# A change to a kernel

A Trainium2 kernel in Tile for eight cores. Each change is traced through the code before it is run; then its result is given, and at the end why.

## The inputs

From the reference program:

~~~python
kernel_name = 'mk_flamingo_gated_d1_seqx_r4_b375f2'
~~~

The reference program's inputs, by name, type and shape, before any split over the cores:

~~~text
x: bfloat16 [4, 512, 512]
ctx_1024: bfloat16 [4, 512, 256]
g_xattn: bfloat16 [1]
g_ffn: bfloat16 [1]
L0_xattn_in_proj_w: bfloat16 [512, 256]
L0_xattn_conv_w: bfloat16 [512, 4]
L0_xattn_conv_b: bfloat16 [512]
L0_xattn_x_proj_w: bfloat16 [48, 512]
L0_xattn_dt_proj_w: bfloat16 [512, 16]
L0_xattn_dt_proj_b: bfloat16 [512]
L0_xattn_A_log: bfloat16 [512, 16]
L0_xattn_D: bfloat16 [512]
L0_ffn_W1: bfloat16 [7, 512, 512]
L0_ffn_Wg: bfloat16 [7, 512, 512]
L0_ffn_W2: bfloat16 [7, 512, 512]
L0_ffn_Ws1: bfloat16 [512, 512]
L0_ffn_Wsg: bfloat16 [512, 512]
L0_ffn_Ws2: bfloat16 [512, 512]
L0_ffn_gate_w: bfloat16 [512, 7]
L0_ffn_gate_b: bfloat16 [7]
L0_ffn_biases: bfloat16 [7]
~~~

## The kernel

This version passes the check below.

~~~python
import concourse.bass as bass
from concourse import mybir
from concourse.masks import make_identity
from concourse.kernels.custom_comms.mesh import tile_mesh_alltoall_device, tile_mesh_allgather_device
BF = mybir.dt.bfloat16
F32 = mybir.dt.float32
U32 = mybir.dt.uint32
I32 = mybir.dt.int32
ACT = mybir.ActivationFunctionType
ALU = mybir.AluOpType
AX = mybir.AxisListType
GROUPS = [list(range(8))]
B, L, DX, DM, NS, DR = 4, 512, 512, 256, 16, 16
NE = 7
CHUNKS = [(0, 256), (256, 256)]
NR = 4
def input_shard_spec():
    return {
        "ctx_1024": (("core_b", "hbm"), None, None),
        "L0_xattn_dt_proj_w": ("core_a", None),
        "L0_xattn_dt_proj_b": ("core_a",),
        "L0_xattn_A_log": ("core_a", None),
        "L0_xattn_D": ("core_a",),
    }
def kernel(tc, ins, outs):
    nc = tc.nc
    out = outs[0]
    V, S, G, T = nc.vector, nc.scalar, nc.gpsimd, nc.tensor
    from contextlib import ExitStack
    with ExitStack() as es:
        const = es.enter_context(tc.sbuf_pool(name="const", bufs=1))
        work = es.enter_context(tc.sbuf_pool(name="work", bufs=2))
        dram = es.enter_context(tc.tile_pool(name="dram", bufs=1, space=bass.MemoryType.DRAM))
        psm = es.enter_context(tc.psum_pool(name="psm", bufs=1))
        ssm_sb = tc.sbuf_pool(name="ssm_sb", bufs=1)
        sp = ssm_sb.__enter__()
        S.preload_act_table_set("exp_and_others")
        order = tc.manual_schedule()
        order.__enter__()
        ctx_sb = sp.tile([128, 4, DM], BF, name="ctx_sb", tag="cdl", bufs=1)
        w_sb = sp.tile([128, 2, 2, DM], BF, name="w_sb", tag="wsz", bufs=1)
        nc.sync.dma_start(out=w_sb[:], in_=ins["L0_xattn_in_proj_w"][:, :].rearrange("(h p t) d -> p h t d", h=2, t=2))
        S.dma_start(out=ctx_sb[:], in_=ins["ctx_1024"][0].rearrange("(t p) d -> p t d", p=128))
        cw_bf = sp.tile([128, 2, 2, 4], BF, name="cw_bf")
        nc.sync.dma_start(out=cw_bf[:], in_=ins["L0_xattn_conv_w"][:, :].rearrange("(h p t) k -> p h t k", h=2, t=2))
        xp_sb = sp.tile([48, 512], BF, name="xp_sb")
        S.dma_start(out=xp_sb[:], in_=ins["L0_xattn_x_proj_w"][:, :])
        cb_row = sp.tile([128, 512], BF, name="cb_row")
        G.memset(cb_row[:], 0.0)
        nc.sync.dma_start(out=cb_row[0:1, :], in_=ins["L0_xattn_conv_b"][:].unsqueeze(0))
        dtw_sb = sp.tile([128, 2, DR], BF, name="dtw_sb")
        S.dma_start(out=dtw_sb[:], in_=ins["L0_xattn_dt_proj_w"][:, :].rearrange("(p t) r -> p t r", t=2))
        dtwT = sp.tile([DR + 1, 128, 2], BF, name="dtwT")
        nc.sync.dma_start(out=dtwT[DR:DR + 1, :, :].rearrange("o p t -> o (p t)"), in_=ins["L0_xattn_dt_proj_b"][:].unsqueeze(0))
        alog = sp.tile([128, 2, NS], BF, name="alog")
        S.dma_start(out=alog[:], in_=ins["L0_xattn_A_log"][:, :].rearrange("(p t) r -> p t r", t=2))
        bias_bc = const.tile([128, 8], BF, name="bias_bc")
        V.memset(bias_bc[:], -1e30)
        ident = const.tile([128, 128], BF, name="ident")
        make_identity(nc, ident[:])
        pidx_i = const.tile([128, 1], I32, name="pidx_i")
        G.iota(pidx_i[:], pattern=[[0, 1]], base=0, channel_multiplier=1)
        pid = nc.sync.partition_id()
        half_v = nc.vector.partition_id() // 4
        G.dma_start(out=bias_bc[:, 0:NE], in_=ins["L0_ffn_biases"][:].unsqueeze(0).broadcast_to([128, NE]))
        g_bf = const.tile([128, 2], BF, name="g_bf")
        G.dma_start(out=g_bf[:, 0:1], in_=ins["g_xattn"][:].unsqueeze(0).broadcast_to([128, 1]))
        G.dma_start(out=g_bf[:, 1:2], in_=ins["g_ffn"][:].unsqueeze(0).broadcast_to([128, 1]))
        D_bf = sp.tile([128, 2], BF, name="D_bf")
        G.dma_start(out=D_bf[:], in_=ins["L0_xattn_D"][:].rearrange("(p t) -> p t", t=2))
        gb_col = const.tile([NE, 1], BF, name="gb_col")
        G.dma_start(out=gb_col[:], in_=ins["L0_ffn_gate_b"][:].unsqueeze(1))
        gw_sb = sp.tile([128, 4, NE], BF, name="gw_sb")
        G.dma_start(out=gw_sb[:], in_=ins["L0_ffn_gate_w"][:, :].rearrange("(k p) e -> p k e", p=128))
        xflat = ins["x"][:, :, :].rearrange("b l d -> (b l) d")
        z_sb = sp.tile([128, 2, 512], BF, name="z_sb")
        nc.sync.dma_start(out=z_sb[:], in_=xflat[bass.ds((pid % 4) * 512 + (pid // 4) * 256, 256), :].rearrange("(p t) d -> p t d", t=2))
        xt_sb = []
        for c, (l0, Lc) in enumerate(CHUNKS):
            n = Lc // 8
            xt = const.tile([4 * n, 512], BF, name=f"xt{c}")
            for b in range(4):
                nc.sync.dma_start(out=xt[b * n:(b + 1) * n, :], in_=ins["x"][b, bass.ds(l0 + pid * n, n), :])
            xt_sb.append(xt)
        w1s, wgs, w2s = [None] * 8, [None] * 8, [None] * 8
        def load_slot(s, srcs, pool=None, **kw):
            for lst, nm, src in zip((w1s, wgs, w2s), ("w1", "wg", "w2"), srcs):
                t = (pool or const).tile([128, 4, 512], BF, name=f"{nm}_{s}")
                nc.sync.dma_start(out=t[:], in_=src, **kw)
                lst[s] = t
        def load_routed(s, pool=None, **kw):
            e = nc.sync.value_load(bidx[0:1, s:s + 1], min_val=0, max_val=NE - 1)
            load_slot(s, [ins[k][bass.ds(e, 1), :, :].rearrange("o (k p) h -> p (o k) h", p=128) for k in ("L0_ffn_W1", "L0_ffn_Wg", "L0_ffn_W2")], pool, **kw)
        def load_all_weights():
            load_slot(7, [ins[k][:, :].rearrange("(k p) h -> p k h", p=128) for k in ("L0_ffn_Ws1", "L0_ffn_Wsg", "L0_ffn_Ws2")])
            for s in range(NR):
                load_routed(s)
        ssm_ps = tc.psum_pool(name="ssm_ps", bufs=1)
        sps = ssm_ps.__enter__()
        def misc(shape, name, dt=F32, bufs=2):
            return psm.tile(shape, dt, name=name, tag="misc", bufs=bufs)
        mhalf = const.tile([128, 1], F32, name="mhalf")
        V.memset(mhalf[:], -0.5)
        halves = sp.tile([128, 256], BF, name="halves")
        G.memset(halves[:], 0.5)
        xpad = sp.tile([128, 4, 3 + 512], BF, name="xpad")
        V.memset(xpad[:, :, 0:3], 0.0)
        pidx = const.tile([128, 1], F32, name="pidx")
        V.tensor_copy(pidx[:], pidx_i[:])
        I4 = sp.tile([128, 128, 4], BF, name="I4")
        V.tensor_copy(I4[:], ident[:].unsqueeze(2).broadcast_to([128, 128, 4]))
        I16 = sp.tile([128, 128, NS], BF, name="I16")
        G.tensor_copy(I16[:], ident[:].unsqueeze(2).broadcast_to([128, 128, NS]))
        dtlo = []
        for c, (l0, Lc) in enumerate(CHUNKS):
            dl = sp.tile([DR + 1, Lc], BF, name=f"dtlo{c}")
            G.memset(dl[:], 1.0)
            dtlo.append(dl)
        dA_bufs = []
        for i in range(5):
            d = sp.tile([128, 4, 256], F32, name=f"dA{i}")
            G.memset(d[:, :, 0:1], 0.0)
            dA_bufs.append(d)
        diagD = sp.tile([128, 2, 128], BF, name="diagD")
        Dv = sp.tile([128, 2], F32, name="Dv")
        G.tensor_copy(Dv[:], D_bf[:])
        for t in range(2):
            G.tensor_scalar(diagD[:, t, :], ident[:], Dv[:, t:t + 1], None, op0=ALU.mult)
        warm = sp.tile([128, 128], BF, name="warm")
        V.memset(warm[:], 0.0)
        wps = misc([128, 128], "wps")
        for i in range(20):
            T.matmul(wps[:], warm[:], warm[:], start=True, stop=True)
        V.tensor_scalar(cw_bf[:], cw_bf[:], 0.5, None, op0=ALU.mult)
        diagcw = sp.tile([128, 4, 128, 4], BF, name="diagcw", tag="diag", bufs=1)
        def mk_diag(e):
            V.tensor_tensor(diagcw[:, e], I4[:], cw_bf[:, e // 2, e % 2, :].unsqueeze(1).broadcast_to([128, 128, 4]), op=ALU.mult)
        mk_diag(0)
        WT = sp.tile([128, 2, 4, 128], BF, name="WT")
        ctxT = sp.tile([128, 2, 512], BF, name="ctxT")
        for dk in range(2):
            pt = sps.tile([128, 4, 128], BF, name="ptw", tag="dbu", bufs=2)
            for e in range(4):
                T.transpose(pt[:, e, :], w_sb[:, e // 2, e % 2, dk * 128:(dk + 1) * 128], ident[:])
            (S.copy if dk else V.tensor_copy)(WT[:, dk], pt[:])
        for hl_ in range(2):
            pt = misc([128, 2, 2, 128], "pt", BF)
            for q in range(2):
                lt = hl_ * 2 + q
                for dk in range(2):
                    T.transpose(pt[:, dk, q, :], ctx_sb[:, lt, dk * 128:(dk + 1) * 128], ident[:])
            (S.copy if hl_ else V.tensor_copy)(ctxT[:, :, hl_ * 256:hl_ * 256 + 256], pt[:].rearrange("p a b c -> p a (b c)"))
        u = [sp.tile([128, 4, Lc], BF, name=f"u{c}") for c, (l0, Lc) in enumerate(CHUNKS)]
        xips = {}
        def in_proj_mm(c, ep, **kw):
            l0, Lc = CHUNKS[c]
            xp2 = sps.tile([128, 2, Lc], F32, name="xip", **(kw or dict(tag="dbu", bufs=2)))
            for q in range(2):
                for dk in range(2):
                    T.matmul(xp2[:, q, :], WT[:, dk, ep * 2 + q, :], ctxT[:, dk, l0:l0 + Lc], start=(dk == 0), stop=(dk == 1))
            xips[c, ep] = xp2
        def in_proj_ev(c, ep, cp):
            l0, Lc = CHUNKS[c]
            cp(xpad[:, ep * 2:ep * 2 + 2, 3 + l0:3 + l0 + Lc], xips[c, ep][:])
        zst, zrs = [], []
        def z_stats(t):
            st = work.tile([128, 6], F32, name="st")
            V.bn_stats(st[:], z_sb[:, t, :])
            zst.append(st)
        def z_rstd():
            mvs, ves = [], []
            for t in range(2):
                mvs.append(work.tile([128, 2], F32, name="mv"))
                ves.append(work.tile([128, 1], F32, name="zve"))
            for t in range(2):
                V.bn_aggr(mvs[t][:], zst[t][:])
            V.max(bsort[:], bias_bc[:])
            for t in range(2):
                V.tensor_scalar(ves[t][:], mvs[t][:, 1:2], 1e-5, None, op0=ALU.add)
            for t in range(2):
                rs = work.tile([128, 1], F32, name="rs")
                G.tensor_tensor(rs[:], ves[t][:], mhalf[:], op=ALU.pow)
                zrs.append((mvs[t], rs))
            V.max_index(bidx[:], bsort[:], bias_bc[:])
            V.tensor_scalar(thr[:], bsort[:, 2:3], -1.001, None, op0=ALU.add)
            V.tensor_copy(bidx_f[:], bidx[:])
            V.tensor_scalar(cand[:], bsort[:], thr[:], 0.0, op0=ALU.is_ge, op1=ALU.add, accum_out=nact_f[:])
            V.tensor_scalar(sel8[:], bidx_f[0:8, :], pidx[0:8, :], None, op0=ALU.is_equal)
            V.tensor_copy(nact_i[:], nact_f[:])
        xcs = {}
        def conv_mm(c, ep):
            l0, Lc = CHUNKS[c]
            xc = misc([128, 2, Lc], "xc")
            for q in range(2):
                e = ep * 2 + q
                for k in range(4):
                    T.matmul(xc[:, q, :], diagcw[:, e, :, k], xpad[:, e, l0 + k:l0 + k + Lc], start=(k == 0), stop=False)
                T.matmul(xc[:, q, :], cb_row[:, bass.ds((e // 2) * 256 + e % 2, 128, step=2)], halves[:, 0:Lc], start=False, stop=True)
            xcs[c, ep] = xc
        def conv_th(c, ep):
            xc = xcs[c, ep]
            th = work.tile([128, 2, CHUNKS[c][1]], BF, name="th")
            S.activation(th[:], xc[:], ACT.Tanh)
            xcs[c, ep] = xc, th
        def conv_u(c, ep):
            xc, th = xcs[c, ep]
            V.scalar_tensor_tensor(u[c][:, ep * 2:ep * 2 + 2, :], th[:], 1.0, xc[:], op0=ALU.add, op1=ALU.mult)
        for ep in range(2):
            in_proj_mm(0, ep)
            in_proj_ev(0, ep, S.copy if ep else V.tensor_copy)
        xpT = sp.tile([128, 4, 48], BF, name="xpT")
        xq = sps.tile([128, 4, 48], BF, name="xq", tag="y", bufs=1)
        for e in range(4):
            T.transpose(xq[:, e, :], xp_sb[:, bass.ds((e // 2) * 256 + e % 2, 128, step=2)], ident[0:48, 0:48])
        mk_diag(1)
        conv_mm(0, 0)
        An = sp.tile([128, 2, NS], F32, name="An")
        S.activation(An[:], alog[:], ACT.Exp)
        tg = const.tile([128, 2], F32, name="tg")
        S.activation(tg[:], g_bf[:], ACT.Tanh)
        conv_th(0, 0)
        mk_diag(2)
        mk_diag(3)
        conv_mm(0, 1)
        conv_th(0, 1)
        S.preload_act_table_set("natural_log_exp_and_others")
        V.tensor_copy(xpT[:], xq[:])
        dq = sps.tile([DR, 2, 128], BF, name="dq", tag="y", bufs=1)
        for t in range(2):
            T.transpose(dq[:, t, :], dtw_sb[:, t, :], ident[:])
        in_proj_mm(1, 0)
        in_proj_ev(1, 0, S.copy)
        z_stats(0)
        conv_u(0, 0)
        V.tensor_copy(dtwT[0:DR, :, :].rearrange("r p t -> r t p"), dq[:])
        in_proj_mm(1, 1, tag="y", bufs=1)
        z_stats(1)
        conv_u(0, 1)
        bsort = const.tile([128, 8], BF, name="bsort")
        bidx = const.tile([128, 8], U32, name="bidx")
        thr = const.tile([128, 1], F32, name="thr")
        cand = const.tile([128, 8], F32, name="cand")
        nact_f = const.tile([128, 1], F32, name="nact_f")
        nact_i = const.tile([128, 1], I32, name="nact_i")
        bidx_f = const.tile([128, 8], F32, name="bidx_f")
        sel8 = const.tile([8, 8], BF, name="sel8")
        uo, cbc, BT = [], [], []
        a0 = {}
        xds, bts = {}, {}
        def xproj_mm(c):
            l0, Lc = CHUNKS[c]
            xd = misc([48, Lc], "xd")
            for e in range(4):
                T.matmul(xd[:], xpT[:, e, :], u[c][:, e, :], start=(e == 0), stop=(e == 3))
            nq = Lc // 128
            bt = misc([128, nq, NS], "bt")
            for q in range(nq):
                for e in range(4):
                    T.matmul(bt[:, q, :], u[c][:, e, q * 128:(q + 1) * 128], xpT[:, e, 16:32], start=(e == 0), stop=(e == 3))
            xds[c], bts[c] = xd, bt
        def xproj_dtlo(c):
            (S.copy if c else V.tensor_copy)(dtlo[c][0:DR, :], xds[c][0:DR, :])
        crows = []
        def load_c(c, i):
            Lc = CHUNKS[c][1]
            cb_t = sp.tile([128, NS // 2, Lc], BF, name=f"cbc{c}_{i}", tag=f"cbc{(2 * c + i) % 3}", bufs=1)
            nc.sync.dma_start(out=cb_t[:], in_=crows[c][i * 8:(i + 1) * 8, :].unsqueeze(0).broadcast_to([128, NS // 2, Lc]))
            cbc[c].append(cb_t)
        def xproj_bc(c):
            l0, Lc = CHUNKS[c]
            nq = Lc // 128
            bt_sb = sp.tile([128, nq, NS], BF, name=f"BT{c}")
            S.copy(bt_sb[:], bts[c][:])
            BT.append(bt_sb)
            crow = sp.tile([48, Lc], BF, name=f"crow{c}")
            S.copy(crow[32:48, :], xds[c][32:48, :])
            crow_d = dram.tile([NS, Lc], BF, name=f"crow_d{c}")
            nc.sync.dma_start(out=crow_d[:], in_=crow[32:48, :])
            crows.append(crow_d)
            cbc.append([])
            for i in range(2 if c == 0 else 1):
                load_c(c, i)
        def own_u(c):
            o = sp.tile([128, 2, CHUNKS[c][1]], BF, name=f"uo{c}")
            V.tensor_copy(o[:], u[c][:, bass.ds(half_v * 2, 2), :])
            uo.append(o)
        delta, du, duT, dps, xms = [], [], [], [], []
        def dt_mm(c):
            l0, Lc = CHUNKS[c]
            dp = misc([128, 2, Lc], "dp")
            dps.append(dp)
            for t in range(2):
                T.matmul(dp[:, t, :], dtwT[:, :, t], dtlo[c][:], start=True, stop=True)
        def dt_clamp(c):
            l0, Lc = CHUNKS[c]
            xm = sp.tile([128, 2, Lc], F32, name=f"delta{c}", **(dict(tag="cdl", bufs=1) if c else {}))
            xms.append(xm)
            delta.append(xm)
            du.append(sp.tile([128, 2, Lc], BF, name=f"du{c}"))
            duT.append(sp.tile([128, Lc // 128, 2, 128], BF, name=f"duT{c}"))
        def soft_act(c):
            for t in range(2):
                S.activation(xms[c][:, t, :], dps[c][:, t, :], ACT.Abs)
                S.activation(xms[c][:, t, :], xms[c][:, t, :], ACT.Exp, scale=-1.0)
                S.activation(xms[c][:, t, :], xms[c][:, t, :], ACT.Ln, bias=1.0)
        def soft_max(c, t):
            V.scalar_tensor_tensor(delta[c][:, t, :], dps[c][:, t, :], 0.0, xms[c][:, t, :], op0=ALU.max, op1=ALU.add)
        def mk_du(c, t, eng):
            eng.tensor_tensor(du[c][:, t, :], delta[c][:, t, :], uo[c][:, t, :], op=ALU.mult)
        tps_ = {}
        def duT_mm(c, t):
            nq = CHUNKS[c][1] // 128
            tp = misc([128, nq, 128], "tp", BF)
            for q in range(nq):
                T.transpose(tp[:, q, :], du[c][:, t, q * 128:(q + 1) * 128], ident[:])
            tps_[c, t] = tp
        def duT_ev(c, t, cp):
            cp(duT[c][:, :, t, :], tps_[c, t][:])
        def mk_a0(c):
            for t in range(2):
                a = sp.tile([128, NS], BF, name=f"a0_{c}_{t}")
                S.activation(a[:], An[:, t, :], ACT.Exp, scale=delta[c][:, t, 0:1])
                a0[c, t] = a
        db = []
        def alloc_db(c):
            db.append([sp.tile([128, 128, NS], BF, name=f"db{c}_{q}", **(dict(tag="diag", bufs=1) if (c, q) == (1, 0) else {})) for q in range(CHUNKS[c][1] // 128)])
        alloc_db(0)
        def mk_db(c, q, n0, n1, eng):
            eng.tensor_tensor(db[c][q][:, :, n0:n1], I16[:, :, n0:n1], BT[c][:, q, n0:n1].unsqueeze(1).broadcast_to([128, 128, n1 - n0]), op=ALU.mult)
        xproj_mm(0)
        V.tensor_scalar(An[:], An[:], -1.0, None, op0=ALU.mult)
        tgh = const.tile([128, 2], F32, name="tgh")
        V.tensor_scalar(tgh[:], tg[:], 0.5, None, op0=ALU.mult)
        xproj_dtlo(0)
        dt_mm(0)
        xproj_bc(0)
        own_u(0)
        dt_clamp(0)
        z_rstd()
        for g in range(4):
            mk_db(0, 1, 4 * g, 4 * g + 4, G)
        mk_db(0, 0, 0, 4, V)
        soft_act(0)
        soft_max(0, 0)
        mk_du(0, 0, V)
        duT_mm(0, 0)
        soft_max(0, 1)
        duT_ev(0, 0, V.tensor_copy)
        mk_du(0, 1, V)
        sz = sp.tile([128, 2, 512], BF, name="sz", tag="wsz", bufs=1)
        zns, zts = [], []
        znb = []
        def sz_nb(t):
            mv, rs = zrs[t]
            nb = work.tile([128, 1], F32, name="nb")
            V.scalar_tensor_tensor(nb[:], mv[:, 0:1], -1.0, rs[:], op0=ALU.mult, op1=ALU.mult)
            znb.append(nb)
        def sz_norm(t):
            mv, rs = zrs[t]
            nb = znb[t]
            zn = work.tile([128, 512], BF, name="zn")
            S.activation(zn[:], z_sb[:, t, :], ACT.Identity, scale=rs[:], bias=nb[:])
            zns.append(zn)
        def sz_th(t):
            zt = work.tile([128, 512], BF, name="zt")
            S.activation(zt[:], zns[t][:], ACT.Tanh, scale=0.5)
            zts.append(zt)
        def sz_mul(t):
            V.scalar_tensor_tensor(sz[:, t, :], zts[t][:], 1.0, zns[t][:], op0=ALU.add, op1=ALU.mult)
        gwp = const.tile([128, 4, NE], BF, name="gwp")
        def make_gate():
            gq = misc([NE, 4, 128], "gq", BF)
            for kt in range(4):
                T.transpose(gq[:, kt, :], gw_sb[:, kt, :], ident[:])
            gT = sp.tile([NE, 4, 128], BF, name="gT")
            S.copy(gT[:], gq[:])
            gp = misc([128, 4, NE], "gp")
            for kt in range(4):
                T.matmul(gp[:, kt, :], gT[:, kt, :], sel8[0:NE, 0:NE], start=True, stop=True)
            S.copy(gwp[:], gp[:])
        a0h = {}
        GN = 4
        NG = NS // GN
        groups = [(c, t, g) for c in range(len(CHUNKS)) for t in range(2) for g in range(NG)]
        dAs, pbs, hs, hcs, ys, sends, recvs = {}, {}, {}, {}, {}, {}, {}
        def mk_dA(i):
            c, t, g = groups[i]
            Lc = CHUNKS[c][1]
            dA = dA_bufs[i % 5]
            for j in range(GN):
                S.activation(dA[:, j, 1:Lc], delta[c][:, t, 1:Lc], ACT.Exp, scale=An[:, t, g * GN + j:g * GN + j + 1])
            dAs[i] = dA
        def mk_dBu(i):
            c, t, g = groups[i]
            Lc = CHUNKS[c][1]
            nq, per_bank = Lc // 128, 512 // Lc
            pb = sps.tile([128, GN, Lc], F32, name="pb", tag="dbu", bufs=2)
            for j in range(GN // per_bank):
                n0 = g * GN + j * per_bank
                js = slice(j * per_bank, (j + 1) * per_bank)
                for q in range(nq):
                    T.matmul(pb[:, js, q * 128:(q + 1) * 128], duT[c][:, q, t, :], db[c][q][:, :, n0:n0 + per_bank].rearrange("p l n -> p n l"),
                             start=(q == 0), stop=(q == nq - 1 and not c), skip_group_check=True)
                if c:
                    T.matmul(pb[:, js, 0:1], ident[:], a0h[c, t][:, n0:n0 + per_bank].unsqueeze(2), start=False, stop=True, skip_group_check=True)
            pbs[i] = pb
        def scan(i):
            c, t, g = groups[i]
            h = sp.tile([128, GN, CHUNKS[c][1]], BF, name="h", bufs=4)
            for js in (slice(0, 2), slice(2, 4)) if i == len(groups) - 1 else (slice(0, 4),):
                V.tensor_tensor_scan(h[:, js].rearrange("p a b -> p (a b)"), dAs[i][:, js].rearrange("p a b -> p (a b)"),
                                     pbs[i][:, js].rearrange("p a b -> p (a b)"), 0.0, op0=ALU.mult, op1=ALU.add)
            hs[i] = h
        def mk_hc(i):
            c, t, g = groups[i]
            gs = slice(g * GN, (g + 1) * GN)
            hc = sp.tile([128, GN, CHUNKS[c][1]], BF, name="hc", bufs=3)
            last = i == len(groups) - 1
            for js in (slice(0, 2), slice(2, 4)) if last else (slice(0, 4),):
                eng = V if t == 1 and g == NG - 1 and not (last and js.start == 0) else G
                o = (g * GN) % 8
                eng.tensor_tensor(hc[:, js], hs[i][:, js], cbc[c][g * GN // 8][:, o + js.start:o + js.stop, :], op=ALU.mult)
            hcs[i] = hc
        hls = {}
        def keep_last(i):
            c, t, g = groups[i]
            if g == 0:
                hls[c, t] = sp.tile([128, NS], BF, name=f"hl{c}_{t}")
            G.tensor_copy(hls[c, t][:, g * GN:(g + 1) * GN], hs[i][:, :, CHUNKS[c][1] - 1])
        def carry(c, t):
            a0h[c + 1, t] = const.tile([128, NS], BF, name=f"a0h{c}_{t}")
            G.tensor_tensor(a0h[c + 1, t][:], a0[c + 1, t][:], hls[c, t][:], op=ALU.mult)
        def mk_y(i):
            c, t, g = groups[i]
            Lc = CHUNKS[c][1]
            if g == 0:
                if t == 0:
                    ys[c] = sps.tile([128, 2, Lc], F32, name="y", tag="y", bufs=1)
                T.matmul(ys[c][:, t, :], diagD[:, t, :], uo[c][:, t, :], start=True, stop=False, skip_group_check=True)
            for j in range(GN):
                T.matmul(ys[c][:, t, :], ident[:], hcs[i][:, j, :], start=False, stop=(g == NG - 1 and j == GN - 1), skip_group_check=True)
        def mk_send(c, t):
            l0, Lc = CHUNKS[c]
            if t == 0:
                sends[c] = const.tile([128, 8, 2, Lc // 8], BF, name=f"send{c}")
            V.scalar_tensor_tensor(sends[c][:, :, t, :], ys[c][:, t, :].rearrange("p (s l) -> p s l", s=8), tgh[:, 0:1],
                                   sz[:, t, l0:l0 + Lc].rearrange("p (s l) -> p s l", s=8), op0=ALU.mult, op1=ALU.mult)
        def a2a(c):
            recvs[c] = const.tile([128, 2, 8, CHUNKS[c][1] // 8], BF, name=f"recv{c}")
            tile_mesh_alltoall_device(tc, recvs[c][:], sends[c][:], "R p S t f -> S p t R f", replica_groups=GROUPS)
        x1s, xnT, wbc, outp = {}, {}, {}, {}
        def route_steps(c):
            l0, Lc = CHUNKS[c]
            n = Lc // 8
            tk = 4 * n
            st_ = {}
            def r0():
                xp_ = misc([tk, 512], "x1p")
                T.matmul(xp_[:], ident[0:tk, 0:tk], xt_sb[c][:], start=True, stop=False, skip_group_check=True)
                for kt in range(4):
                    T.matmul(xp_[:, bass.ds((kt // 2) * 256 + kt % 2, 128, step=2)], recvs[c][:, kt % 2, (kt // 2) * 4:(kt // 2) * 4 + 4, :].rearrange("p b l -> p (b l)"), ident[:], start=False, stop=(kt == 3), skip_group_check=True)
                st_["xp"] = xp_
                pe = work.tile([tk, 8], F32, name="pe")
                G.memset(pe[:], 0.0)
                st_["pe"] = pe
            def x1_ev():
                x1 = const.tile([tk, 512], F32, name=f"x1{c}")
                S.copy(x1[:], st_["xp"][:])
                x1s[c] = x1
            def bn(src, nm_=True):
                st = work.tile([tk, 6], F32, name="st2")
                V.bn_stats(st[:], src[:])
                mv = work.tile([tk, 2], F32, name="mv2")
                V.bn_aggr(mv[:], st[:])
                ve = work.tile([tk, 1], F32, name="ve")
                V.tensor_scalar(ve[:], mv[:, 1:2], 1e-5, None, op0=ALU.add)
                nm = work.tile([tk, 1], F32, name="nm")
                if nm_:
                    V.tensor_scalar(nm[:], mv[:, 0:1], -1.0, None, op0=ALU.mult)
                r = work.tile([tk, 1], F32, name="r")
                G.tensor_tensor(r[:], ve[:], mhalf[0:tk, 0:1], op=ALU.pow)
                st_["mv"], st_["r"], st_["nm"] = mv, r, nm
            def r1():
                bn(st_["xp"])
                nb = work.tile([tk, 1], F32, name="nb2")
                G.tensor_tensor(nb[:], st_["nm"][:], st_["r"][:], op=ALU.mult)
                st_["nb"] = nb
            def r1p():
                bn(st_["xp"], False)
            def xr_act():
                xr = work.tile([tk, 512], BF, name="xr")
                S.activation(xr[:], st_["xp"][:], ACT.Identity, scale=st_["r"][:], bias=st_["nb"][:])
                st_["xr"] = xr
            def xr_dve():
                xr = work.tile([tk, 512], BF, name="xr")
                V.tensor_scalar(xr[:], x1s[c][:], st_["mv"][:, 0:1], st_["r"][:], op0=ALU.subtract, op1=ALU.mult)
                st_["xr"] = xr
            def tr(filler=None):
                xnp = misc([128, 4, tk], "xnp", BF)
                for kt in range(4):
                    T.transpose(xnp[:, kt, :], st_["xr"][:, kt * 128:(kt + 1) * 128], ident[0:tk, 0:tk])
                xn = const.tile([128, 4, tk], BF, name=f"xnT{c}")
                if c:
                    S.copy(xn[:, 0:2], xnp[:, 0:2])
                    V.tensor_copy(xn[:, 2:4], xnp[:, 2:4])
                else:
                    S.copy(xn[:], xnp[:])
                xnT[c] = xn
                if filler:
                    filler()
                lg = misc([tk, NE], "lg")
                for kt in range(4):
                    T.matmul(lg[:], xn[:, kt, :], gwp[:, kt, :], start=(kt == 0), stop=False)
                T.matmul(lg[:], gb_col[:].broadcast_to([NE, tk]), sel8[0:NE, 0:NE], start=False, stop=True)
                st_["lg"] = lg
                xw = const.tile([128, 4, tk], BF, name=f"xw{c}7", bufs=1)
                S.activation(xw[:], xnp[:], ACT.Copy, scale=tgh[:, 1:2])
                xws[c, 7] = xw
            def mx():
                mx = work.tile([tk, 1], F32, name="mx")
                V.tensor_reduce(mx[:], st_["lg"][:], axis=AX.X, op=ALU.max, negate=True)
                st_["mx"] = mx
            def ex():
                ps_ = work.tile([tk, 1], F32, name="psx")
                S.activation(st_["pe"][:, 0:NE], st_["lg"][:], ACT.Exp, bias=st_["mx"][:], accum_out=ps_[:])
                st_["ps"] = ps_
            def r6():
                pe = st_["pe"]
                rp = work.tile([tk, 1], F32, name="rp")
                V.reciprocal(rp[:], st_["ps"][:])
                bi = work.tile([tk, 8], F32, name="bi")
                V.scalar_tensor_tensor(bi[:], pe[:], rp[:], bsort[0:tk, :], op0=ALU.mult, op1=ALU.add)
                b8 = work.tile([tk, 8], F32, name="b8")
                V.max(b8[:], bi[:])
                wm = work.tile([tk, 8], F32, name="wm")
                ws = work.tile([tk, 1], F32, name="ws")
                V.scalar_tensor_tensor(wm[:], bi[:], b8[:, 2:3], pe[:], op0=ALU.is_ge, op1=ALU.mult, accum_out=ws[:])
                V.reciprocal(ws[:], ws[:])
                wf = work.tile([tk, 8], BF, name="wf")
                V.tensor_scalar(wf[:], wm[:], ws[:], tgh[0:tk, 1:2], op0=ALU.mult, op1=ALU.mult)
                st_["wf"] = wf
            def wb():
                wf = st_["wf"]
                wb = const.tile([128, 8, tk], BF, name=f"wbc{c}")
                if c:
                    wd = sps.tile([128, 2, 4, tk], F32, name="wbp", tag="dbu", bufs=2)
                for q in (0, 1):
                    wbp = wd[:, q] if c else misc([128, 4, tk], "wbp")[:]
                    for j in range(4 - q):
                        s = q * 4 + j
                        T.matmul(wbp[:, j, :], wf[:, s:s + 1].broadcast_to([tk, 128]), ident[0:tk, 0:tk], start=True, stop=True)
                    if q == 0:
                        S.copy(wb[:, 0:1, :], wbp[:, 0:1, :])
                        S.copy(wb[:, 1:4, :], wbp[:, 1:4, :])
                    else:
                        S.copy(wb[:, 4:7, :], wbp[:, 0:3, :])
                wbc[c] = wb
            return dict(x1_ev=x1_ev, r0=r0, r1=r1, r1p=r1p, xr_act=xr_act, xr_dve=xr_dve, tr=tr, mx=mx, ex=ex, r6=r6, wb=wb)
        xws, hpss, ths, hids = {}, {}, {}, {}
        def ex_xw(c, s, eng):
            tk = CHUNKS[c][1] // 2
            xw = const.tile([128, 4, tk], BF, name="xw", tag="xw", bufs=3)
            eng.tensor_tensor(xw[:], xnT[c][:], wbc[c][:, s, :].unsqueeze(1).broadcast_to([128, 4, tk]), op=ALU.mult)
            xws[c, s] = xw
        def ex_mm(c, s, i=None):
            tk = CHUNKS[c][1] // 2
            if not i:
                if (c, s) in ((0, 7), (0, 0), (0, 1), (0, 2), (1, 7), (1, NR - 1)):
                    hpss[c, s] = [misc([128, 4, tk], f"hps_{q}")[:] for q in range(2)]
                else:
                    hp = sps.tile([128, 2, 4, tk], F32, name="hps", tag="dbu", bufs=2)
                    hpss[c, s] = [hp[:, q] for q in range(2)]
            hps = hpss[c, s]
            for i_ in ((0, 1) if i is None else (i,)):
                w, xx = ((w1s, xnT[c]), (wgs, xws.get((c, s))))[i_]
                for ht in range(4):
                    for kt in range(4):
                        T.matmul(hps[i_][:, ht, :], w[s][:, kt, ht * 128:(ht + 1) * 128], xx[:, kt, :], start=(kt == 0), stop=(kt == 3))
        def ex_act(c, s):
            tk = CHUNKS[c][1] // 2
            th = const.tile([128, 4, tk], BF, name="eth", **(dict(tag="eth17", bufs=1) if (c, s) == (1, 7) else dict(tag="eth", bufs=2)))
            S.activation(th[:], hpss[c, s][0], ACT.Tanh, scale=0.5)
            ths[c, s] = th
        def ex_dve(c, s):
            tk = CHUNKS[c][1] // 2
            sl = const.tile([128, 4, tk], BF, name="esl", tag="esl", bufs=2)
            V.scalar_tensor_tensor(sl[:], ths[c, s][:], 1.0, hpss[c, s][0], op0=ALU.add, op1=ALU.mult)
            hid = const.tile([128, 4, tk], BF, name="hid", tag="hid", bufs=3)
            V.tensor_tensor(hid[:], sl[:], hpss[c, s][1], op=ALU.mult)
            hids[c, s] = hid
        def ex_w2(c, s, first):
            if first:
                tk = CHUNKS[c][1] // 2
                if c == 0:
                    outp[c] = psm.tile([tk, 512], F32, name=f"outp{c}", tag=f"outp{c}", bufs=1)
                else:
                    outp[c] = sps.tile([tk, 512], F32, name=f"outp{c}", tag="y", bufs=1)
            for ht in range(4):
                T.matmul(outp[c][:], hids[c, s][:, ht, :], w2s[s][:, ht, :], start=(first and ht == 0), stop=False, skip_group_check=True)
        def ex_w2_cols(c, s):
            for q in range(2):
                for ht in range(4):
                    T.matmul(outp[c][:, q * 256:(q + 1) * 256], hids[c, s][:, ht, :], w2s[s][:, ht, q * 256:(q + 1) * 256], start=False, stop=False, skip_group_check=True)
        def finish(c, tail):
            l0, Lc = CHUNKS[c]
            n = Lc // 8
            tk = 4 * n
            for q in range(2):
                qs = slice(q * 256, (q + 1) * 256)
                ob = tail.tile([tk, 256], BF, name=f"ob{c}_{q}")
                V.tensor_tensor(ob[:], outp[c][:, qs], x1s[c][:, qs], op=ALU.add)
                ev = tail.tile([tk, 8, 256], BF, name=f"every{c}_{q}")
                tile_mesh_allgather_device(tc, ev[:], ob[:], "R p f -> S p R f", replica_groups=GROUPS)
                for b in range(4):
                    eng = nc.scalar if b % 2 == 0 and c else nc.sync
                    eng.dma_start(out=out[b, l0:l0 + Lc, qs].rearrange("(r j) d -> j r d", r=8), in_=ev[b * n:(b + 1) * n])
        R0, R1 = route_steps(0), route_steps(1)
        L0 = [7] + list(range(NR))
        ln_set, exp_set = "natural_log_exp_and_others", "exp_and_others"
        early = {
            -1: [lambda: duT_mm(0, 1), lambda: duT_ev(0, 1, S.copy)],
            0: [lambda: in_proj_ev(1, 1, S.copy), lambda: conv_mm(1, 0), lambda: S.preload_act_table_set(exp_set), lambda: conv_th(1, 0)],
            1: [lambda: conv_mm(1, 1), lambda: conv_th(1, 1), lambda: S.preload_act_table_set(ln_set)],
            3: [lambda: xproj_mm(1), lambda: xproj_dtlo(1), lambda: xproj_bc(1), lambda: dt_mm(1), lambda: dt_clamp(1), lambda: soft_act(1)],
            4: [lambda: S.preload_act_table_set(exp_set), lambda: sz_norm(0)],
            5: [lambda: mk_a0(1), lambda: sz_norm(1)],
            6: [lambda: duT_mm(1, 0), lambda: duT_mm(1, 1), lambda: duT_ev(1, 0, S.copy), lambda: duT_ev(1, 1, S.copy), lambda: sz_th(0)],
            7: [lambda: sz_th(1)],
            8: [make_gate],
            11: [R0["xr_act"], R0["x1_ev"], R0["tr"]],
            12: [R0["mx"], R0["ex"], lambda: ex_mm(0, 7), lambda: ex_act(0, 7)],
            13: [R0["wb"], lambda: ex_xw(0, 0, V), lambda: ex_xw(0, 1, G), lambda: ex_mm(0, 0, 0), lambda: ex_act(0, 0), lambda: ex_w2(0, 7, True), lambda: ex_mm(0, 0, 1)],
            14: [lambda: ex_mm(0, 1), lambda: ex_act(0, 1), lambda: ex_xw(0, 2, G)],
            15: [lambda: ex_mm(0, 2), lambda: ex_act(0, 2), lambda: ex_xw(0, 3, G)],
        }
        first = {10: [R0["r0"]]}
        pre_hc = {10: [R0["r1"]]}
        late = {
            -1: [lambda: mk_db(0, 0, 4, 8, V)],
            0: [lambda: mk_db(0, 0, 8, 16, V), lambda: sz_nb(0), lambda: sz_nb(1), load_all_weights],
            1: [lambda: conv_u(1, 0)],
            2: [lambda: conv_u(1, 1)],
            3: [lambda: own_u(1)],
            4: [lambda: alloc_db(1), lambda: mk_db(1, 1, 0, 8, V), lambda: soft_max(1, 0), lambda: mk_du(1, 0, G), lambda: mk_db(1, 0, 0, 8, V), lambda: soft_max(1, 1), lambda: mk_du(1, 1, G)],
            6: [lambda: mk_db(1, 0, 8, 16, V), lambda: load_c(1, 1), lambda: carry(0, 0)],
            7: [lambda: mk_db(1, 1, 8, 16, V), lambda: sz_mul(0)],
            8: [lambda: carry(0, 1)],
            12: [R0["r6"], lambda: ex_dve(0, 7)],
            13: [lambda: ex_dve(0, 0)],
            14: [lambda: ex_dve(0, 1)],
        }
        LA, LB = 3, 1
        n_g = len(groups)
        nA = 0
        def y_send(k):
            mk_y(k)
        def send(k):
            c, t, g = groups[k]
            if g == NG - 1:
                if t == 0 and c:
                    mk_send(c, 0)
                if t == 1:
                    if c == 0:
                        sz_mul(1)
                    for q in (0, 1) if c == 0 else (1,):
                        mk_send(c, q)
                    a2a(c)
        ny = 0
        for i in range(-LA, n_g):
            if i + LB >= 0 and i + LB < n_g:
                mk_dBu(i + LB)
            if i >= 0:
                scan(i)
            for f in first.get(i, ()):
                f()
            done = []
            while ny < n_g and (ny <= i - 2 or (ny == i - 1 and ny in hcs and groups[ny][1:] == (1, NG - 1))):
                mk_y(ny)
                done.append(ny)
                ny += 1
            for f in early.get(i, ()):
                f()
            while nA < n_g and nA <= i + LA and groups[nA][0] < len(delta) and (groups[nA][0] == 0 or i >= 5):
                mk_dA(nA)
                nA += 1
            for f in pre_hc.get(i, ()):
                f()
            if i >= 0:
                mk_hc(i)
                if groups[i][0] + 1 < len(CHUNKS):
                    keep_last(i)
            for k in done:
                send(k)
            for f in late.get(i, ()):
                f()
        mk_y(n_g - 2)
        ex_w2(0, 0, False)
        mk_y(n_g - 1)
        send(n_g - 1)
        ex_dve(0, 2)
        ex_mm(0, 3)
        ex_act(0, 3)
        ex_w2(0, 1, False)
        R1["r0"]()
        ex_dve(0, 3)
        R1["r1p"]()
        R1["x1_ev"]()
        ex_w2(0, 2, False)
        R1["xr_dve"]()
        R1["tr"](lambda: ex_w2(0, 3, False))
        R1["mx"]()
        R1["ex"]()
        ex_mm(1, 7, 0)
        ex_act(1, 7)
        R1["r6"]()
        ex_mm(1, 7, 1)
        order.__exit__(None, None, None)
        nact = nc.values_load(nact_i[0:1, 0:1], min_val=3, max_val=7)
        ssm_sb.__exit__(None, None, None)
        def optional(c, s):
            if s >= NE:
                return
            with tc.If(nact > s):
                ex_xw(c, s, V)
                ex_mm(c, s)
                ex_act(c, s)
                ex_dve(c, s)
                ex_w2(c, s, False)
                optional(c, s + 1)
        with tc.sbuf_pool(name="tail_sb", bufs=1) as tail:
            nact_s = nc.sync.value_load(nact_i[0:1, 0:1], min_val=3, max_val=7)
            for s in range(NR, NE):
                load_routed(s, tail, cond=nact_s > s, bounds_check="skip_entire_dma")
            optional(0, NR)
            with tc.manual_schedule():
                R1["wb"]()
                ex_dve(1, 7)
                ex_xw(1, 0, V)
                ex_xw(1, 1, V)
                finish(0, tail)
                for j, s in enumerate(L0):
                    if j:
                        ex_mm(1, s)
                        ex_act(1, s)
                        ex_w2(1, L0[j - 1], j == 1)
                        ex_dve(1, s)
                    if 0 < j and j + 2 < len(L0):
                        ex_xw(1, L0[j + 2], V)
                ex_w2_cols(1, L0[-1])
            optional(1, NR)
            finish(1, tail)
        ssm_ps.__exit__(None, None, None)
~~~

## The check

Each version is built for the chip and then run in the instruction-level simulator with its race detector on. The run must end, and the outputs must be finite and agree with the reference within bounds. A version can fail by a data race, a semaphore race, a deadlock, NaN or inf, wrong values, a read of memory that it has not written, or a refusal by the build. The simulator fills memory that was never written with NaN and refuses most reads of bytes that still belong to an earlier tile. Tile gives a tile its slot at its first write; tiles of one tag take their slots in the order in which the code first writes them, while other ready work may be reordered; a deadlock over slots is found when the kernel is built.

## Change 1, to the kernel above

~~~diff
--- before.py
+++ after.py
@@ -167,6 +167,14 @@
             st = work.tile([128, 6], F32, name="st")
             V.bn_stats(st[:], z_sb[:, t, :])
             zst.append(st)
+        def bias_order():
+            V.max(bsort[:], bias_bc[:])
+            V.max_index(bidx[:], bsort[:], bias_bc[:])
+            V.tensor_scalar(thr[:], bsort[:, 2:3], -1.001, None, op0=ALU.add)
+            V.tensor_copy(bidx_f[:], bidx[:])
+            V.tensor_scalar(cand[:], bsort[:], thr[:], 0.0, op0=ALU.is_ge, op1=ALU.add, accum_out=nact_f[:])
+            V.tensor_scalar(sel8[:], bidx_f[0:8, :], pidx[0:8, :], None, op0=ALU.is_equal)
+            V.tensor_copy(nact_i[:], nact_f[:])
         def z_rstd():
             mvs, ves = [], []
             for t in range(2):
@@ -174,19 +182,12 @@
                 ves.append(work.tile([128, 1], F32, name="zve"))
             for t in range(2):
                 V.bn_aggr(mvs[t][:], zst[t][:])
-            V.max(bsort[:], bias_bc[:])
             for t in range(2):
                 V.tensor_scalar(ves[t][:], mvs[t][:, 1:2], 1e-5, None, op0=ALU.add)
             for t in range(2):
                 rs = work.tile([128, 1], F32, name="rs")
                 G.tensor_tensor(rs[:], ves[t][:], mhalf[:], op=ALU.pow)
                 zrs.append((mvs[t], rs))
-            V.max_index(bidx[:], bsort[:], bias_bc[:])
-            V.tensor_scalar(thr[:], bsort[:, 2:3], -1.001, None, op0=ALU.add)
-            V.tensor_copy(bidx_f[:], bidx[:])
-            V.tensor_scalar(cand[:], bsort[:], thr[:], 0.0, op0=ALU.is_ge, op1=ALU.add, accum_out=nact_f[:])
-            V.tensor_scalar(sel8[:], bidx_f[0:8, :], pidx[0:8, :], None, op0=ALU.is_equal)
-            V.tensor_copy(nact_i[:], nact_f[:])
         xcs = {}
         def conv_mm(c, ep):
             l0, Lc = CHUNKS[c]
@@ -234,7 +235,6 @@
         conv_u(0, 0)
         V.tensor_copy(dtwT[0:DR, :, :].rearrange("r p t -> r t p"), dq[:])
         in_proj_mm(1, 1, tag="y", bufs=1)
-        z_stats(1)
         conv_u(0, 1)
         bsort = const.tile([128, 8], BF, name="bsort")
         bidx = const.tile([128, 8], U32, name="bidx")
@@ -287,10 +287,10 @@
         delta, du, duT, dps, xms = [], [], [], [], []
         def dt_mm(c):
             l0, Lc = CHUNKS[c]
-            dp = misc([128, 2, Lc], "dp")
+            dp = [misc([128, Lc], f"dp{t}") for t in range(2)]
             dps.append(dp)
             for t in range(2):
-                T.matmul(dp[:, t, :], dtwT[:, :, t], dtlo[c][:], start=True, stop=True)
+                T.matmul(dp[t][:], dtwT[:, :, t], dtlo[c][:], start=True, stop=True)
         def dt_clamp(c):
             l0, Lc = CHUNKS[c]
             xm = sp.tile([128, 2, Lc], F32, name=f"delta{c}", **(dict(tag="cdl", bufs=1) if c else {}))
@@ -300,11 +300,11 @@
             duT.append(sp.tile([128, Lc // 128, 2, 128], BF, name=f"duT{c}"))
         def soft_act(c):
             for t in range(2):
-                S.activation(xms[c][:, t, :], dps[c][:, t, :], ACT.Abs)
+                S.activation(xms[c][:, t, :], dps[c][t][:], ACT.Abs)
                 S.activation(xms[c][:, t, :], xms[c][:, t, :], ACT.Exp, scale=-1.0)
                 S.activation(xms[c][:, t, :], xms[c][:, t, :], ACT.Ln, bias=1.0)
         def soft_max(c, t):
-            V.scalar_tensor_tensor(delta[c][:, t, :], dps[c][:, t, :], 0.0, xms[c][:, t, :], op0=ALU.max, op1=ALU.add)
+            V.scalar_tensor_tensor(delta[c][:, t, :], dps[c][t][:], 0.0, xms[c][:, t, :], op0=ALU.max, op1=ALU.add)
         def mk_du(c, t, eng):
             eng.tensor_tensor(du[c][:, t, :], delta[c][:, t, :], uo[c][:, t, :], op=ALU.mult)
         tps_ = {}
@@ -336,10 +336,11 @@
         xproj_bc(0)
         own_u(0)
         dt_clamp(0)
-        z_rstd()
+        bias_order()
         for g in range(4):
             mk_db(0, 1, 4 * g, 4 * g + 4, G)
         mk_db(0, 0, 0, 4, V)
+        z_stats(1)
         soft_act(0)
         soft_max(0, 0)
         mk_du(0, 0, V)
@@ -565,7 +566,7 @@
         def ex_mm(c, s, i=None):
             tk = CHUNKS[c][1] // 2
             if not i:
-                if (c, s) in ((0, 7), (0, 0), (0, 1), (0, 2), (1, 7), (1, NR - 1)):
+                if (c, s) in ((0, 7), (0, 0), (0, 1), (1, 7), (1, NR - 1)):
                     hpss[c, s] = [misc([128, 4, tk], f"hps_{q}")[:] for q in range(2)]
                 else:
                     hp = sps.tile([128, 2, 4, tk], F32, name="hps", tag="dbu", bufs=2)
@@ -594,26 +595,37 @@
                 if c == 0:
                     outp[c] = psm.tile([tk, 512], F32, name=f"outp{c}", tag=f"outp{c}", bufs=1)
                 else:
-                    outp[c] = sps.tile([tk, 512], F32, name=f"outp{c}", tag="y", bufs=1)
+                    outp[c] = [psm.tile([tk, 512], F32, name="outp1a", tag="outp0", bufs=1)[:, 0:256], sps.tile([tk, 512], F32, name="outp1b", tag="y", bufs=1)[:, 0:256]]
+            if c:
+                for ht in range(4):
+                    for q in range(2):
+                        T.matmul(outp[c][q], hids[c, s][:, ht, :], w2s[s][:, ht, q * 256:(q + 1) * 256], start=(first and ht == 0), stop=False, skip_group_check=True)
+                return
             for ht in range(4):
                 T.matmul(outp[c][:], hids[c, s][:, ht, :], w2s[s][:, ht, :], start=(first and ht == 0), stop=False, skip_group_check=True)
         def ex_w2_cols(c, s):
             for q in range(2):
                 for ht in range(4):
-                    T.matmul(outp[c][:, q * 256:(q + 1) * 256], hids[c, s][:, ht, :], w2s[s][:, ht, q * 256:(q + 1) * 256], start=False, stop=False, skip_group_check=True)
+                    T.matmul(outp[c][q], hids[c, s][:, ht, :], w2s[s][:, ht, q * 256:(q + 1) * 256], start=False, stop=False, skip_group_check=True)
         def finish(c, tail):
             l0, Lc = CHUNKS[c]
             n = Lc // 8
             tk = 4 * n
+            obs, evs = [], []
             for q in range(2):
                 qs = slice(q * 256, (q + 1) * 256)
                 ob = tail.tile([tk, 256], BF, name=f"ob{c}_{q}")
-                V.tensor_tensor(ob[:], outp[c][:, qs], x1s[c][:, qs], op=ALU.add)
-                ev = tail.tile([tk, 8, 256], BF, name=f"every{c}_{q}")
-                tile_mesh_allgather_device(tc, ev[:], ob[:], "R p f -> S p R f", replica_groups=GROUPS)
+                V.tensor_tensor(ob[:], outp[c][q] if c else outp[c][:, qs], x1s[c][:, qs], op=ALU.add)
+                obs.append(ob)
+                evs.append(tail.tile([tk, 8, 256], BF, name=f"every{c}_{q}"))
+            with tc.collective(replica_groups=GROUPS, shared_outs=[ev[:] for ev in evs], sems=2) as cc:
+                incs = [cc.remote_dma_broadcast_einops(evs[q][:], obs[q][:], remote_sem=cc.sems[q], repeat="R p f -> S p R f") for q in range(2)]
+                for q in range(2):
+                    cc.wait_inc(cc.sems[q], incs[q], acquire=[evs[q][:]])
+            for q in range(2):
                 for b in range(4):
                     eng = nc.scalar if b % 2 == 0 and c else nc.sync
-                    eng.dma_start(out=out[b, l0:l0 + Lc, qs].rearrange("(r j) d -> j r d", r=8), in_=ev[b * n:(b + 1) * n])
+                    eng.dma_start(out=out[b, l0:l0 + Lc, q * 256:(q + 1) * 256].rearrange("(r j) d -> j r d", r=8), in_=evs[q][b * n:(b + 1) * n])
         R0, R1 = route_steps(0), route_steps(1)
         L0 = [7] + list(range(NR))
         ln_set, exp_set = "natural_log_exp_and_others", "exp_and_others"
@@ -631,14 +643,14 @@
             12: [R0["mx"], R0["ex"], lambda: ex_mm(0, 7), lambda: ex_act(0, 7)],
             13: [R0["wb"], lambda: ex_xw(0, 0, V), lambda: ex_xw(0, 1, G), lambda: ex_mm(0, 0, 0), lambda: ex_act(0, 0), lambda: ex_w2(0, 7, True), lambda: ex_mm(0, 0, 1)],
             14: [lambda: ex_mm(0, 1), lambda: ex_act(0, 1), lambda: ex_xw(0, 2, G)],
-            15: [lambda: ex_mm(0, 2), lambda: ex_act(0, 2), lambda: ex_xw(0, 3, G)],
+            15: [lambda: ex_w2(0, 0, False), lambda: ex_xw(0, 3, G)],
         }
         first = {10: [R0["r0"]]}
         pre_hc = {10: [R0["r1"]]}
         late = {
             -1: [lambda: mk_db(0, 0, 4, 8, V)],
-            0: [lambda: mk_db(0, 0, 8, 16, V), lambda: sz_nb(0), lambda: sz_nb(1), load_all_weights],
-            1: [lambda: conv_u(1, 0)],
+            0: [lambda: mk_db(0, 0, 8, 16, V), z_rstd, load_all_weights],
+            1: [lambda: sz_nb(0), lambda: sz_nb(1), lambda: conv_u(1, 0)],
             2: [lambda: conv_u(1, 1)],
             3: [lambda: own_u(1)],
             4: [lambda: alloc_db(1), lambda: mk_db(1, 1, 0, 8, V), lambda: soft_max(1, 0), lambda: mk_du(1, 0, G), lambda: mk_db(1, 0, 0, 8, V), lambda: soft_max(1, 1), lambda: mk_du(1, 1, G)],
@@ -647,7 +659,6 @@
             8: [lambda: carry(0, 1)],
             12: [R0["r6"], lambda: ex_dve(0, 7)],
             13: [lambda: ex_dve(0, 0)],
-            14: [lambda: ex_dve(0, 1)],
         }
         LA, LB = 3, 1
         n_g = len(groups)
@@ -693,27 +704,29 @@
                 send(k)
             for f in late.get(i, ()):
                 f()
+        ex_dve(0, 1)
         mk_y(n_g - 2)
-        ex_w2(0, 0, False)
         mk_y(n_g - 1)
         send(n_g - 1)
+        ex_mm(0, 2)
+        ex_act(0, 2)
+        ex_w2(0, 1, False)
         ex_dve(0, 2)
+        R1["r0"]()
+        R1["r1p"]()
+        R1["x1_ev"]()
         ex_mm(0, 3)
         ex_act(0, 3)
-        ex_w2(0, 1, False)
-        R1["r0"]()
+        R1["xr_dve"]()
+        R1["tr"](lambda: ex_w2(0, 2, False))
         ex_dve(0, 3)
-        R1["r1p"]()
-        R1["x1_ev"]()
-        ex_w2(0, 2, False)
-        R1["xr_dve"]()
-        R1["tr"](lambda: ex_w2(0, 3, False))
         R1["mx"]()
         R1["ex"]()
         ex_mm(1, 7, 0)
         ex_act(1, 7)
         R1["r6"]()
         ex_mm(1, 7, 1)
+        ex_w2(0, 3, False)
         order.__exit__(None, None, None)
         nact = nc.values_load(nact_i[0:1, 0:1], min_val=3, max_val=7)
         ssm_sb.__exit__(None, None, None)
~~~

### Trace

1. The hunks in order.
 - `bias_order()` takes the sort of `bias_bc` out of `z_rstd`: `bsort`, `bidx`, `thr`, `bidx_f`, `cand`, `nact_f`, `sel8`, `nact_i`.
 - `z_stats(1)` leaves its place before `conv_u(0, 1)`.
 - `dt_mm` makes two `misc` tiles of [128, 256] F32 in place of one [128, 2, 256]. `soft_act` and `soft_max` index `dps[c][t][:]`.
 - `bias_order()` replaces the early `z_rstd()`. `z_stats(1)` comes after `mk_db(0, 0, 0, 4, V)`.
 - `ex_mm(0, 2)` moves from tag `misc` to tag `dbu`.
 - `outp[1]` becomes two column halves, in tags `outp0` and `y`. `ex_w2` and `ex_w2_cols` index by q.
 - `finish` sends both halves in one collective with two semaphores.
 - The schedule moves `z_rstd` to late 0, `sz_nb` to late 1, `ex_w2(0, 0)` to early 15, and reorders the tail.

2. Sort and statistics. Could a reader come before `bias_order`? The tiles `bsort` to `sel8` are made after `conv_u(0, 1)`, and the call follows `dt_clamp(0)`. The readers are `load_all_weights` (late 0), `make_gate` (early 8), `r6` (late 12) and `values_load` at the end. `pidx` is copied near the top. All come later, under the same names.

3. `z_rstd` at late 0 reads `zst[0]` and `zst[1]`; `z_stats(1)` ran before the loop, so the list has two entries. It appends two items to `zrs`; `sz_nb` reads them at late 1 and `sz_norm` at early 4 and 5. The tags `mv`, `zve`, `rs` and `nb` have two buffers and two tiles each. GpSimd runs the `pow` behind `mk_hc(0)` and `keep_last(0)`, both fed by `scan(0)`; the VectorE `sz_nb` waits for that `pow`. Nothing earlier in the GpSimd order needs a VectorE instruction from late 1, so there is no cycle.

4. `misc` has two slots. For c = 0, `xproj_mm(0)` fills both with `xd` and `bt`. Then `dp0` and `dp1` need both free, while the lines `S.copy(bt_sb[:], bts[c][:])` and `S.copy(crow[32:48, :], xds[c][32:48, :])` stand in `xproj_bc(0)`, after `dt_mm(0)`. Is that a slot deadlock? Those ScalarE copies depend on `xproj_mm(0)` and on earlier work, not on `dt_mm`. TensorE waits, ScalarE proceeds, both slots come free. The old single `dp` already had to wait for one such late reader; the second adds one of the same independent kind.

5. The next `misc` tile is `tp` of `duT_mm(0, 0)`. It needs `dp0`, whose last reader is `soft_max(0, 0)`, before it in code. `mk_du(0, 0, V)` feeds the transpose and needs no new `misc` slot. `soft_max(0, 1)` frees `dp1`, and `duT_mm(0, 1)` at early -1 takes it. `conv_mm(1, 0)` (early 0) follows `duT_ev(0, 0)`; `conv_mm(1, 1)` (early 1) follows `duT_ev(0, 1)`. For c = 1, `xd` and `bt` wait for `conv_u(1, 0)` and `conv_u(1, 1)` at late 1 and 2, before early 3. `xproj_bc(1)` precedes `dt_mm(1)`. Both `dp` are read by late 4; the next `misc` is `duT_mm(1, 0)` at early 6. The chain closes.

6. Loop end. `ex_mm(0, 1)` at early 14 takes two `misc` slots, and its `ex_dve` now comes after the loop. Does a `misc` tile start in between? Early 15 holds only `ex_w2(0, 0, False)` and `ex_xw(0, 3, G)`. The next is `x1p` of `R1["r0"]`, after `ex_dve(0, 1)`. `outp[0]` exists since early 13 and `hids[0, 0]` since late 13.

7. `ex_mm(0, 2)` in `dbu`: [128, 2, 4, 128] F32 is 4096 B, the size of `pb`, with each q on its own 2 KiB bank. The slots of pb 14 and 15 are freed by `scan(14)` and `scan(15)`, earlier. `ex_mm(0, 3)` takes the other slot. `wbp` of `R1["wb"]` waits for `ex_dve(0, 2)`, earlier in code.

8. Tail by engine.
 - TensorE: mk_y 14, mk_y 15, mm(0,2), w2(0,1), r0, mm(0,3), transposes, w2(0,2), `lg`, mm(1,7), w2(0,3).
 - VectorE: dve(0,1), mk_send, dve(0,2), bn, xr_dve, half of xn, dve(0,3), mx, r6.
 - ScalarE: act(0,2), x1_ev, act(0,3), xn, xw, ex, act(1,7).
 Every wait points back: the transposes need xr_dve, which needs bn and x1_ev, which need r0; w2(0,3) needs dve(0,3). `hid` has three slots: (0,2) reuses (0,7)'s, consumed at early 13; (0,3) reuses (0,0)'s, consumed at early 15. `eth` has two: (0,2) follows dve(0,0), (0,3) follows dve(0,1).
 - `misc`: `lg` takes `x1p`'s slot after bn_stats and x1_ev; `hps_0` and `hps_1` of (1,7) wait for `xnp` and `lg`, whose readers (the two `xn` copies, `xw`, `mx`, `ex`) come earlier.

9. `outp[1]`: `outp1a` has tag `outp0`, one slot. Its first write is `ex_w2(1, 7, True)` at j = 1, after `finish(0, tail)`, whose two adds are the last readers of `outp[0]`; `optional(0, NR)` wrote it earlier still. VectorE issues those adds before `ex_dve(1, 0)`, so TensorE's wait ends. `outp1b` takes `y` after `mk_send(1, 1)` read `ys[1]`. PSUM stays at 2 + 1 + 4 + 1 = 8 banks.

10. Start flags. Each half has start at ht = 0. The Trainium skill's PSUM page says that a first matmul clears the written bits of the whole 2 KiB bank; the halves are in different banks, so neither clears the other. At ht = 1 to 3, and for later s, both accumulate. Every route with c = 1, `optional` included, goes through the `if c:` branch, and `finish` picks `outp[c][q] if c`. Shapes [128, 256] match `ob`.

11. `finish`: do the two sends share a count? Each has `remote_sem=cc.sems[q]` and its own `incs[q]`, and `wait_inc(..., acquire=[evs[q][:]])` precedes the output DMAs of that half. `shared_outs` names both destinations. The sources `obs[q]` and the tiles `evs[q]` are distinct by name. A core sends both before waiting, so no core waits on a peer that has not sent. The insides of `tc.collective` are not printed; nothing visible mixes the semaphores. The output slice q * 256 matches `evs[q]`.

12. Nothing found fails. The riskiest new access is the first write of `dp1`, taking a slot still read by a later line; it closes on `S.copy(bt_sb[:], bts[c][:])` and the `crow` copy, which do not depend on `dt_mm(0)`. The unprinted collective leaves some doubt. The forecast is a pass.

Verdict before the run: it passes the check (chance of passing: 80 in 100).

### Result

The version passed the check.

## Why change 1 passed

A near version deadlocked:

~~~text
concourse.bass_interp.DeadlockException: Deadlock detected!
Tile hid_1429 (needed by I-1389, BassTileConditionalBlock from kernel.py::735) is waiting for a slot of tag 'hid' (without tag= or offset=, a tile's tag is its name) of pool 'const' (bufs=3); only 1 of that tag's slots is held (by hid_1262), but this control-flow block can't start until as many are free as its body uses.
If the tiles on a line above must be live at the same time, raise bufs= for their tag or give some of them another tag.
Core 0, ins I-1531, InstMatmult from kernel.py::552 deadlocked waiting for instruction I-1485, InstMatmult from kernel.py::579 to start in instruction I-1531
[cut]
~~~

From that version to this one:

~~~diff
--- before.py
+++ after.py
@@ -727,4 +727,5 @@
         R1["r6"]()
         ex_mm(1, 7, 1)
+        ex_w2(0, 3, False)
         order.__exit__(None, None, None)
         nact = nc.values_load(nact_i[0:1, 0:1], min_val=3, max_val=7)
@@ -747,5 +748,4 @@
             with tc.manual_schedule():
                 R1["wb"]()
-                ex_w2(0, 3, False)
                 ex_dve(1, 7)
                 ex_xw(1, 0, V)
~~~

The easiest place to break was the release of `hid` before the conditional blocks. `hid` has `bufs=3`. `optional(0, NR)` nests s = 4, 5 and 6, and each level calls `ex_dve`, so the body uses three `hid` tiles. The message gives the rule: the block cannot start until as many slots are free as its body uses.

The near version put `ex_w2(0, 3, False)` after `R1["wb"]()` in the tail, behind `optional(0, NR)`. The message says that one slot is held, by `hid_1262`. That is the tile of (0, 3), whose only reader is `ex_w2(0, 3, False)`; every earlier `hid` tile has its reader ahead of the block. Two free slots are too few for three. The block waits for that reader. The second message line, likely a matmul of `wb` waiting for one of `ex_mm` in the block, shows why the reader cannot come first: the manual order puts it behind `wb`.

This version reads the tile right after `ex_mm(1, 7, 1)`, before `order.__exit__(None, None, None)` and before any If. All three slots can then come free. `ex_dve(1, 7)` makes its tile only after the block. The kernel before the change was protected by `R1["tr"](lambda: ex_w2(0, 3, False))`, also ahead of the block.

On a chip. No chip run of this version is shown, and a pass in the simulator leaves that open.

The trace in hindsight. The forecast was right. No step decided the real risk: step 8 placed w2(0,3) last and counted `hid` up to (0,3), but stopped before the three tiles of `optional(0, NR)`.

Step 2, "The readers are", is incomplete: `tr` also reads `sel8` from early 11, and the tail reads `bidx` and `nact_i`; all come later.

Step 7, "waits for `ex_dve(0, 2)`", is wrong: `optional(0, NR)` comes before `R1["wb"]()` and takes up to three `dbu` tiles first.

Step 10, "Every route with c = 1", is too wide: `ex_w2_cols(1, L0[-1])` has no `if c:` branch and indexes `outp[c][q]` itself, which is also correct.

Step 11, "no core waits on a peer that has not sent", is false: the output DMAs wait for all senders' counts.

Step 12 named `dp1` as riskiest; the near version's deadlock lay elsewhere. The pass settles the unprinted collective's doubt for the checker.

To carry over. When the last read of a tile is moved across a Tile If block, count the slots of its tag that tiles first written in the block body use, nested levels included, and check that they can all be free before the block starts.
